# A change to a kernel

A Trainium2 kernel in raw Bass. Each change is traced through the code before it is run; then its result is given, and at the end why.

## The inputs

From the reference program:

~~~python
kernel_name = 'mk_decoder_postln_d1_seqx_r4_542f23'
~~~

The reference program's inputs, by name, type and shape:

~~~text
x: float32 [8, 512, 256]
ctx_1024: float32 [8, 512, 256]
L0_attn_Wqkv: float32 [256, 768]
L0_attn_Wout: float32 [256, 256]
L0_xattn_w_q: float32 [256, 256]
L0_xattn_b_q: float32 [256]
L0_xattn_w_k: float32 [256, 256]
L0_xattn_b_k: float32 [256]
L0_xattn_w_v: float32 [256, 256]
L0_xattn_b_v: float32 [256]
L0_xattn_w_o: float32 [256, 256]
L0_xattn_b_o: float32 [256]
L0_ffn_gate_w: float32 [8, 256]
L0_ffn_we_gate: float32 [8, 256, 256]
L0_ffn_we_up: float32 [8, 256, 256]
L0_ffn_we_down: float32 [8, 256, 256]
L0_ffn_ws_gate: float32 [512, 256]
L0_ffn_ws_up: float32 [512, 256]
L0_ffn_ws_down: float32 [256, 512]
~~~

## The kernel

This version passes the check below. Parts that the changes do not touch are left out, as marked.

~~~python
import concourse.bass as bass
from concourse import mybir
from contextlib import ExitStack
from dataclasses import dataclass, field
import numpy as np
F32 = mybir.dt.float32
F32R = mybir.dt.float32r
ALU = mybir.AluOpType
ACT = mybir.ActivationFunctionType
AX = mybir.AxisListType
P = 128
B, T, D = 8, 512, 256
H, HD = 16, 16
TT = T // P
FC = D // P
HG = 4
NG = H // HG
HM = H // FC
NSC, RING = 3, 4
# ... lines 20 to 27 left out
SIDE = 64
NPROD = 3 * HD
HI, LO = 0, 1
SLOTS = 4
# ... lines 32 to 34 left out
SELF, CROSS = 0, 1
# ... lines 36 to 68 left out
C5 = {
# ... lines 70 to 72 left out
    12: [("xt", 0, 7)], 13: [("nm1", 0, 6)], 14: [("xt", 1, 7)], 15: [("cq", 0, 7)],
}
C6 = {
    0: [("ck", 0, 7)], 1: [("nm1", 1, 6), ("ot1", 0, 5)], 2: [("ot1", 1, 5), ("cq", 1, 7)],
    3: [("ot1", 2, 5), ("ck", 1, 7)], 4: [("ot1", 3, 5), ("cv", 0, 7)], 5: [("nm1", 2, 6), ("cv", 1, 7)], 7: [("nt1", 0, 5)],
# ... lines 78 to 87 stand in the diff
SPLIT = ("q", "k", "ck", "cq", "xt", "nt0", "nt1", "nm0", "nm1", "x", "c")
def exists(b):
    return not isinstance(b, int) or 0 <= b < B
# ... lines 91 to 93 left out
class Half:
# ... lines 95 to 119 left out
    def ring_users(self):
        users = []
        for s in range(STEPS):
            turn = self.maxima(s)
# ... lines 124 to 130 left out
    def owners(self):
        last = self.before.owners() if self.before else [None] * RING
# ... lines 133 to 145 left out
    return kind in PER and kind not in ("x", "c")
def job_at(kind):
    return NM_AT if kind in ("nm0", "nm1") else JOB_AT
# ... lines 149 to 155 left out
        before = (CROSS, b - 3) if exists(b - 3) else (SELF, b - 1)
    else:
        before = (SELF, b + LAG) if exists(b + LAG) else (CROSS, b - 1)
    return alive(before)
def values_room(inst):
    return 2 if isinstance(inst[1], int) and inst in ((SELF, 1), (CROSS, B - 2)) else inst[0]
# ... lines 162 to 165 left out
def first(k, before=None):
    cur, nxt, prv = alive((SELF, k)), alive((CROSS, k - 2)), alive((CROSS, k - 3))
    return Half("first", shifted(TASKS[FIRST], k), before, cur, nxt, prv, alive((SELF, k - 1)), prv,
                k=k, loads={2: [("x", k + 1), ("xin", k)]}, cross={1: (k - 2, 0), 6: (k - 2, 1)},
                stacks=stacks_of(cur, nxt, prv), result={14: k - 3}, clear=k)
def second(k, before=None):
# ... lines 172 to 174 left out
def before_loop():
    lead = first(-1)
    lead.loads, lead.clear = {0: [("x", 0)]}, None
    own = second(-1, lead)
    own.loads = {8: [("x", 1)]}
    own.table = {**own.table, 11: [("x", 0, 1)], 15: [("q", 0, 1)]}
    s0, s1, s2, c0 = (SELF, 0), (SELF, 1), (SELF, 2), (CROSS, 0)
    own0 = Half("own0", S0, own, s0, s1, None, None, None, loads={2: [("xin", 0), ("x", 2)]}, own={3: (1, 0), 7: (1, 1)},
                stacks=stacks_of(s0, s1, None), clear=0)
    own1 = Half("own1", S1, own0, s1, s2, s0, None, s0, loads={2: [("c", 0)], 11: [("xin", 1)]}, own={3: (2, 0), 7: (2, 1)},
                stacks=stacks_of(s1, s2, s0), clear=1)
    own2 = Half("own2", S2, own1, s2, c0, s1, s0, s1, loads={2: [("x", 3)], 11: [("xin", 2)]}, cross={1: (0, 0), 6: (0, 1)},
                stacks=stacks_of(s2, c0, s1), clear=2)
# ... lines 188 to 190 left out
def behind_loop():
    s7, c4, c5, c6, c7 = (SELF, B - 1), (CROSS, B - 4), (CROSS, B - 3), (CROSS, B - 2), (CROSS, B - 1)
    seventh = first(B - 1, second(B - 2))
    seventh.table = {**seventh.table, **shifted(S7, B - 1)}
# ... lines 195 to 203 stand in the diff
    return b * PER[kind] + n + 1
def upto_x1b(b):
    return b * (TT + 1) + TT
def wait_alone(eng, s, value, met, least):
# ... lines 208 to 245 stand in the diff
        mv = sb("mv", [P, TT, 2])
        rstd = sb("rstd", [P, TT, 1])
# ... lines 248 to 254 left out
        x2_rows = x2[0:B * T, :].rearrange("(i t p) d -> i p t d", t=TT, p=P)
        raw_w = [sem("raw_w0"), sem("raw_w1")]
        w_hi, w_ready, consts = sem("w_hi"), sem("w_ready"), sem("consts")
        consts_dma = sem("consts_dma")
        in_sem = {n: sem(f"{n}_in") for n in ("x", "c", "xin")}
        job_done = {k: sem(f"{k}_done") for k in PER if k not in ("x", "c")}
        read = {k: sem(f"{k}_read") for k in job_done}
        hi_done = {k: sem(f"{k}_hi") for k in SPLIT}
        lo_done = {k: sem(f"{k}_lo") if k in ("q", "k", "x", "c") else read[k] for k in SPLIT}
        sin_done = {k: sem(f"{k}_sin") for k in ("q", "k")}
        roped = {k: sem(f"{k}_roped") for k in ("q", "k")}
        self_out = [sem(f"self_out{m}") for m in range(FC)]
        cross_out = [sem(f"cross_out{m}") for m in range(FC)]
        stack_in = [[sem(f"stack_in{a}{g}") for g in range(NG)] for a in range(2)]
        smax_done, max_done, st_done, exp_done, pv_done, oev_done = (
            [sem(f"{n}{a}") for a in range(2)] for n in ("smax", "max", "st", "exp", "pv", "oev"))
# ... lines 271 to 277 stand in the diff
                half(h)
            with eng.Fori(3, B - 1) as k:
                half(first(k, second(k - 1)))
                half(second(k, first(k)))
            for h in behind_loop():
# ... lines 283 to 288 stand in the diff
        def place_of(n):
            g, u, i = n // (HG * TT), n // TT % HG, n % TT
# ... lines 291 to 296 left out
        def _(sp):
            for a in (SELF, CROSS):
                sp.dma_start(staged_w(a), w_att[:, :, columns(a)]).then_inc(raw_w[a], 16)
            sp.dma_start(trig[:, :, :], tables).then_inc(consts_dma, 16)
            sp.dma_start(bcol[:, :, :], b_cols).then_inc(consts_dma, 16)
            sp.dma_start(bo[:, :], bo_rows).then_inc(consts_dma, 16)
            def mrows(a, b, g):
                sp.wait_ge(read[f"nm{a}"], upto(f"nm{a}", b, g))
                for part in (HI, LO):
                    for par in range(2):
                        row, of = SIDE * par + NPROD + part, slice(2 * TT * par, 2 * TT * par + 2 * TT)
# ... lines 308 to 310 left out
            def stack(inst, before, g):
# ... lines 312 to 319 left out
                for r, (qp, kp) in enumerate(((HI, HI), (HI, LO), (LO, HI))):
                    for s, part in ((0, qp), (1, kp)):
                        src = (hbm_cross if a else hbm_self)[m, rows, 2 * s + part, :]
                        for par in range(2):
                            row = SIDE * par + HD * r
                            sp.dma_start(qk[row:row + HD, s, 2 * g:2 * g + 2, :].bitcast(F32),
                                         src.rearrange("(h y d) t -> y d h t", y=2, d=HD)[par]).then_inc(stack_in[a][g], 16)
            def stacked(a, b, m):
                if isinstance(b, int) and b:
                    for g in (2 * m, 2 * m + 1):
# ... lines 330 to 337 stand in the diff
                        sp.wait_ge(lo_done["x"], upto("x", b - 1, 0))
                    sp.dma_start(raw[:, :, :], xT[b, :, :, :]).then_inc(in_sem["x"], 16)
                elif name == "c":
                    if exists(b + LAG):
                        wait_alone(sp, lo_done["x"], upto("x", b + LAG, 0), consts_dma, 48)
                    else:
                        sp.wait_ge(lo_done["c"], upto("c", b - 1, 0))
                    sp.dma_start(raw[:, :, :], cT[b, :, :, :]).then_inc(in_sem["c"], 16)
                else:
                    if exists(b - 1):
                        wait_alone(sp, read["w0"], upto("w0", b - 1, 1), consts_dma, 48)
                    sp.dma_start(xin[:, :, :], x[b, :, :, :]).then_inc(in_sem["xin"], 16)
            def half(h):
# ... lines 351 to 354 left out
                for s in range(STEPS):
# ... lines 356 to 372 left out
                    if s == 10 and h.clear is not None:
                        sp.dma_start(shares[h.clear, :, :, :], zeros[:, :].unsqueeze(1).to_broadcast([P, CLEAR, ROW])) \
                            .then_inc(cleared, 16)
                        for rows in spare_rows:
                            sp.dma_start(rows[h.clear, :, :, :],
                                         zeros[0:SPARE_P, 0:D].unsqueeze(1).to_broadcast([SPARE_P, SPARE_A, D])) \
                                .then_inc(cleared, 16)
                    if s in h.result and exists(h.result[s]):
                        b = h.result[s]
                        wait_alone(sp, ln_done[CROSS], b * TT + TT, consts_dma, 48)
                        sp.dma_start(x2_rows[b, :, :, :], res[:, :, :]).then_inc(x2_out, 16)
# ... lines 384 to 390 stand in the diff
            nc.gpsimd.memset(ident[:, :], 0.0).then_inc(consts, 1)
            pool.wait_ge(consts, 1)
# ... lines 393 to 403 left out
            def split_lo(kind, b, n, out, value, high):
                pool.wait_ge(hi_done[kind], upto(kind, b, n))
                nc.gpsimd.tensor_tensor(out, value, high.bitcast(F32), ALU.subtract).then_inc(lo_done[kind], 1)
            def half(h):
                for s in range(STEPS):
                    for kind, n, b in h.table.get(s, []):
                        if kind in ("q", "k"):
                            c = 0 if kind == "q" else 1
                            pool.wait_ge(read[kind], upto(kind, b, n))
                            nc.gpsimd.tensor_tensor(rot[:, c, :], rot[:, c, :], trig[:, 1, :], ALU.mult) \
                                .then_inc(sin_done[kind], 1)
                            pool.wait_ge(sin_done[kind], upto(kind, b, n))
                            nc.gpsimd.tensor_tensor(cosq[:, c, :], cosq[:, c, :], rot[:, c, :], ALU.add) \
                                .then_inc(roped[kind], 1)
                        if kind in ("qf", "kf"):
                            c = 0 if kind == "qf" else 1
# ... lines 420 to 426 stand in the diff
                            pool.wait_ge(mv_done[a], b * TT + 2 * n + 2)
                            nc.gpsimd.tensor_tensor(rstd[:, at, :], mv[:, at, 1:2], eps[:, at, :], ALU.add) \
# ... lines 429 to 451 left out
        def _(act):
# ... lines 453 to 459 left out
            def split_hi(kind, b, n, out, value, bias=None):
                if kind in job_done and kind not in ("q", "k"):
                    act.wait_ge(job_done[kind], upto(kind, b, n))
                if bias is None:
                    ins = nc.scalar.activation(out, value, ACT.Copy)
                else:
                    ins = nc.scalar.activation(out, value, ACT.Identity, bias=bias)
                ins.then_inc(hi_done[kind], 1)
# ... lines 468 to 485 left out
            def task(kind, n, b, slot):
# ... lines 487 to 494 left out
                if kind in ("v", "cv"):
# ... lines 496 to 500 left out
                    act.wait_ge(job_done[kind], upto(kind, b, n))
                    nc.scalar.activation(va[:, room, 2 * n:2 * n + 2, :, 0:HD],
                                         bank(slot).rearrange("p (t h d) -> p t h d", t=2, h=H),
                                         ACT.Copy).then_inc(read[kind], 1)
                if kind == "x":
# ... lines 506 to 512 stand in the diff
                if kind in ("ln0", "ln1"):
                    normalize(kind, n, b)
                if kind == "ck":
                    stage_free(b, n)
                    split_hi(kind, b, n, stage[:, n, 2, :], bank(slot), bcol[:, 1, n:n + 1])
                if kind == "cq":
                    stage_free(b, n)
                    split_hi(kind, b, n, stage[:, n, 0, :], bank(slot), bcol[:, 0, n:n + 1])
                if kind == "nt1":
                    room_free((CROSS, b))
                    split_hi(kind, b, n, nf[:, HI, n, :], bank(slot), bcol[:, 2, n:n + 1])
# ... lines 524 to 530 stand in the diff
                a = int(kind[2])
                if a == SELF and n == 0:
                    wait_done(act, job_done["xt"], "xt", b - 1, 1)
                    if exists(b - 1):
                        act.wait_ge(x1b_done, upto_x1b(b - 1))
# ... lines 536 to 575 left out
        def _(dve):
# ... lines 577 to 583 left out
            def split_lo(kind, b, n, out, high, value, bias=None):
                dve.wait_ge(hi_done[kind], upto(kind, b, n))
                if bias is None:
                    ins = nc.vector.tensor_tensor(out, value, high.bitcast(F32), ALU.subtract)
                else:
                    ins = nc.vector.scalar_tensor_tensor(out=out, in0=value, scalar=bias, in1=high.bitcast(F32),
                                                         op0=ALU.add, op1=ALU.subtract)
                ins.then_inc(read[kind], 1)
            def maximum(inst, before, n, slot):
                (a, b), g = inst, n // (HG * TT)
                par, pair, c = place_of(n)
# ... lines 595 to 603 left out
            def task(kind, n, b, slot):
                if kind in ("q", "k"):
# ... lines 606 to 614 left out
                    dve.wait_ge(job_done[kind], upto(kind, b, n))
                    nc.vector.tensor_tensor(cosq[:, c, :], bank(slot), trig[:, 0, :], ALU.mult)
                    nc.vector.stream_shuffle(rot[:, c, :], bank(slot), [p ^ 1 for p in range(32)]) \
                        .then_inc(read[kind], 1)
                if kind == "ck":
                    split_lo(kind, b, n, stage[:, n, 3, :], stage[:, n, 2, :], bank(slot), bcol[:, 1, n:n + 1])
                if kind == "cq":
                    split_lo(kind, b, n, stage[:, n, 1, :], stage[:, n, 0, :], bank(slot), bcol[:, 0, n:n + 1])
                if kind == "nt0":
# ... lines 624 to 630 stand in the diff
                             bank(slot)[0:HG * TT, 0:P])
                if kind in ("ot0", "ot1"):
                    a = int(kind[2])
                    heads = bank(slot).rearrange("p (h e) -> p h e", h=H)
                    if n == 0:
                        before = previous((a, b))
                        if before:
                            dve.wait_ge(job_done[f"nt{before[0]}"], upto(f"nt{before[0]}", before[1], 1))
                    dve.wait_ge(job_done[kind], upto(kind, b, n))
                    nc.vector.reciprocal(rden[:, n, :], heads[:, :, HD]).then_inc(rden_done[a], 1)
                    dve.wait_ge(rden_done[a], upto(kind, b, n))
# ... lines 642 to 647 left out
                        dve.wait_ge(in_sem["xin"], b * 16 + 16)
# ... lines 649 to 666 left out
            def half(h):
                slots = h.slots
                for s in range(STEPS):
                    turn = h.maxima(s)
# ... lines 671 to 683 left out
        def _(pe):
# ... lines 685 to 713 left out
            def turn(n, slot, src):
                for t in range(TT):
                    ins = nc.tensor.transpose(bank(slot)[:, P * t:P * t + P], src[:, t, P * n:P * n + P], ident[:, :])
                return ins
            def job(kind, n, b, slot):
# ... lines 719 to 724 left out
                elif kind == "cq":
                    pe.wait_ge(lo_done["xt"], upto("xt", b, 1))
                    ins = by_feature(kind, n, slot, xg)
                elif kind in ("ot0", "ot1"):
                    pe.wait_ge(oev_done[int(kind[2])], b * NG + NG)
                    for g in range(NG):
                        ins = nc.tensor.transpose(bank(slot)[:, P * g:P * g + P], ot[:, g, P * n:P * n + P], ident[:, :])
                elif kind in ("nt0", "nt1"):
                    a = kind[2]
                    pe.wait_ge(read[f"ot{a}"], upto(f"ot{a}", b, TT - 1))
                    ins = turn(n, slot, on)
                elif kind in ("w0", "w1"):
# ... lines 737 to 742 stand in the diff
                else:
                    a = int(kind[2])
                    pe.wait_ge(max_done[a], b * NMAX + (n + 1) * HG * TT)
                    ins = nc.tensor.transpose(bank(slot)[0:HG * TT, 0:P], nm[:, n % 2, :], ident[:, :])
                ins.then_inc(job_done[kind], 1)
            def scores_max(inst, n, slot):
                (a, b), g = inst, n // (HG * TT)
                par, pair, c = place_of(n)
# ... lines 751 to 784 left out
            def half(h):
# ... lines 786 to 795 left out
                for s in range(STEPS):
                    turn = h.maxima(s)
# ... lines 798 to 812 left out
NE = 8
NSHARED = 2
EXPERTS = list(range(NE, NE + NSHARED)) + list(range(NE))
NX = len(EXPERTS)
I = 256
# ... lines 818 to 822 left out
NCH = CAP // CH
# ... lines 824 to 836 left out
HELD = 3
EARLY = 2
JOBS = [(i, 0) for i in range(B)] + [(i, 1) for i in range(B - EARLY, B)] + [(i, 1) for i in range(B - EARLY)]
LATE = B + EARLY
MARGIN = 4
MOMENTS_AT = {(12, 0): 0, (12, 1): 1, (13, 0): 2, (13, 1): 3, (14, 0): 4, (15, 0): 5, (15, 1): 6}
# ... lines 843 to 856 stand in the diff
        before = sb("before", [P, P], BF16)
# ... lines 858 to 862 left out
        warm = sb("warm", [P, 2, B])
# ... lines 864 to 870 stand in the diff
        ym = sb("ym", [P, MARGIN, TT, D])
# ... lines 872 to 880 left out
        scat = sb("scat", [P, HELD, 2, TT], U32)
        sel = sb("sel", [P, TT + 1, NE], BF16)
        carry = sb("carry", [P, 1, NE])
        xs = sb("xs", [P, NCH, CT, ROW])
        cw = sb("cw", [P, KEPT, CT, 1])
# ... lines 886 to 895 stand in the diff
        ps_dn = ctx.enter_context(nc.psum_tensor("ps_dn", [P, 2, T], F32))
        ps_t = ctx.enter_context(nc.psum_tensor("ps_t", [P, 2, T], F32))
        logits = ps_t[:, 1, 0:TT * NE].rearrange("p (t e) -> p t e", t=TT)
        counts = ps_t[:, 1, P:P + (TT + 1) * NE].rearrange("p (t e) -> p t e", e=NE)
        w_in = [sem("w_in0"), sem("w_in1")]
        wg_in, idx_in = sem("wg_in"), sem("idx_in")
        w_hi, w_lo, consts, ready = sem("we_hi"), sem("we_lo"), sem("consts2"), sem("ready")
        x_in = [sem(f"x2_in{q}") for q in range(HELD)]
        xt_done, xhi_done, xlo_done = sem("xt2_done"), sem("xhi_done"), sem("xlo_done")
        logits_done, shift_done, exp_done, step_done, cnt_done = (
            sem("logits_done"), sem("shift_done"), sem("rexp_done"), sem("step_done"), sem("cnt_done"))
        gu_done, silu_done, h_done, hhi_done, hlo_done = (
            sem("gu_done"), sem("silu_done"), sem("h_done"), sem("hhi_done"), sem("hlo_done"))
        dn_done, ym_done = sem("dn_done"), sem("ym_done")
        sums_out = [sem("sums_out0"), sem("sums_out1")]
        scattered = [sem(f"scattered{q}") for q in range(HELD)]
        xs_in = [sem(f"xs_in{c}") for c in range(NCH)]
        picked = sem("picked")
        added = [sem(f"added{c}") for c in range(NCH)]
        even_in = [sem(f"even_in{s}") for s in range(3)]
        odd_in = [sem(f"odd_in{n}") for n in range(HELD)]
# ... lines 917 to 923 stand in the diff
            if not (isinstance(value, int) and value <= 0):
                eng.wait_ge(s, value)
        def by_pairs(eng, count, body, unit=1):
# ... lines 927 to 950 left out
        def split_next(kk, j):
# ... lines 952 to 955 left out
            par = (j // NCH + 1) % 2
            return n, par, (kk + 1 if par else kk + 2) + 1
        even_rows = sums[0:TOKENS, :].rearrange("(i t p) d -> i p t d", t=TT, p=P)
        odd_rows = x2[0:TOKENS, :].rearrange("(i t p) d -> i p t d", t=TT, p=P)
        @block.sync
        def _(sp):
            def load_block(i):
                sp.dma_start(xin[:, i % HELD, :, 0:D], odd_rows[i]).then_inc(x_in[i % HELD], 16)
# ... lines 964 to 984 stand in the diff
                    load_weights(i + 3, EXPERTS[i + 3])
            def load_chunk(g, c):
                sp.dma_start(xs[:, c, :, :], slots_x[g]).then_inc(xs_in[c], 16)
            for i in range(B - HELD, B):
                sp.wait_ge(scattered[i % HELD], PER_BLOCK * (i // HELD + 1))
# ... lines 990 to 1030 left out
        def _(pool):
# ... lines 1032 to 1036 left out
            nc.gpsimd.memset(xin[:, :, :, D:ROW], 0.0).then_inc(consts, 1)
# ... lines 1038 to 1042 left out
                                    base=0, pattern=[[1, P]], channel_multiplier=-1).then_inc(consts, 1)
            pool.wait_ge(consts, 9)
            rows_x = slots_x.rearrange("g p t d -> (g p t) d")
            for i in range(B):
                q = i % HELD
                pool.wait_ge(step_done, (i + 1) * ROUTE_STEPS)
                for t in range(TT):
                    for c in range(2):
                        nc.gpsimd.indirect_dma_start(
                            rows_x, bass.IndirectOffsetOnAxis(ap=scat[:, q, c, t:t + 1], axis=0), xin[:, q, t, :],
# ... lines 1053 to 1087 left out
                nc.gpsimd.tensor_tensor(shift[:, q, :, :], shift[:, q, :, :], rstd[:, q, :, :], ALU.mult) \
                    .then_inc(rstd_done, 1)
# ... lines 1090 to 1103 stand in the diff
            def scores(i):
                act.wait_ge(shift_done, i + 1)
# ... lines 1106 to 1113 left out
            def h_hi(j, c):
# ... lines 1115 to 1120 left out
                nc.scalar.activation(hf[:, j % 2, HI, c, :], h[:, c, :], ACT.Copy).then_inc(hhi_done, 1)
            def keep(j):
                for pair in range(2):
                    act.wait_ge(dn_done, of_job(j, pair))
                    if pair == 0 and MARGIN <= j < B + MARGIN:
# ... lines 1126 to 1143 stand in the diff
                h_hi(i, 1)
                if i + 1 < B:
# ... lines 1146 to 1171 left out
            def chunk(kk, j):
# ... lines 1173 to 1188 left out
                if nxt:
                    n, par, loaded = nxt
# ... lines 1191 to 1210 left out
                        norm(NORM_AT[j, c])
            for n in range(6, B):
# ... lines 1213 to 1221 stand in the diff
                dve.wait_ge(w_hi, n + 2)
                nc.vector.tensor_tensor(weights[at][:, LO, :, :, :].rearrange("p a f i -> p (a f i)"),
                                        wraw[:, par, :, :, :].rearrange("p a f i -> p (a f i)"),
# ... lines 1225 to 1236 stand in the diff
            mx, total_e, inv, top1, j1, top2, j2, den = (r4[:, k, :, :] for k in range(8))
            shifted, e, s, eq, cand, rest, pos, past, weight = (r32[:, k, :, :] for k in range(9))
# ... lines 1239 to 1307 left out
            def h_lo(j, c):
                dve.wait_ge(hhi_done, of_job(j, c))
                nc.vector.tensor_tensor(hf[:, j % 2, LO, c, :], h[:, c, :], hf[:, j % 2, HI, c, :].bitcast(F32),
# ... lines 1311 to 1320 stand in the diff
                product(i, 1)
                h_lo(i, 1)
                place(i)
                if 1 <= i < 4:
                    split_lo(i, i % 2, i)
# ... lines 1326 to 1348 left out
            def chunk(kk, j):
# ... lines 1350 to 1361 left out
                if nxt:
                    n, par, loaded = nxt
# ... lines 1364 to 1396 left out
        def _(pe):
# ... lines 1398 to 1403 left out
                                               stop=(n == len(pairs) - 1 and k == len(parts) - 1))
                return ins
# ... lines 1406 to 1412 stand in the diff
                ins.then_inc(xt_done, 1)
            def count(i):
                pe.wait_ge(step_done, i * ROUTE_STEPS + SELECTED)
                nc.tensor.matmul(counts[:, :, :], before[:, :], sel[:, :, :], start=True, stop=False)
                for d in range(1, TT + 1):
                    ins = nc.tensor.matmul(counts[:, d:, :], ones[:, :], sel[:, 0:TT + 1 - d, :], start=False,
                                           stop=(d == TT))
                ins.then_inc(cnt_done, 1)
            def gate_up(j, c):
                i, n = JOBS[j]
                for kind in range(2):
                    read = h_done if kind else silu_done
# ... lines 1425 to 1431 left out
            def down(j):
                i, n = JOBS[j]
                pe.wait_ge(hlo_done, of_job(j, IC - 1))
                for pair in range(2):
                    if j == LATE:
                        pe.wait_ge(ym_done, out_of_chunk(CHUNKS - 2 + pair, CT - 1))
                    else:
                        if j > B + MARGIN:
                            pe.wait_ge(total_done, 2 * (j - 1 - B) + pair + 1)
                        else:
                            after(pe, ym_done, out_of_job(j - 1, pair) if j else 0)
                    for half in range(2):
                        t = P * (2 * pair + half)
                        ins = products(ps_dn[:, pair, D * half:D * half + D],
                                       [(lambda a, c=c: hf[:, j % 2, a, c, t:t + P], lambda b, c=c: weights[n][:, b, 2, c, :])
# ... lines 1447 to 1473 stand in the diff
            def chunk_turn(g, p, c, e):
                pe.wait_ge(xs_in[c], 16 * (e + 1))
                if is_chunk(g - 2):
                    pe.wait_ge(xlo_done, TURNS + g - 1)
                else:
                    pe.wait_ge(xlo_done, TURNS)
# ... lines 1480 to 1527 left out
            down(NJ - 1)
# ... lines 1529 to 1539 stand in the diff
        return np.ascontiguousarray(a.reshape(a.shape[0], TT, P, D).transpose(0, 2, 1, 3))
    def by_feature(a):
        return np.ascontiguousarray(a.transpose(0, 2, 1).reshape(a.shape[0], FC, P, T).transpose(0, 2, 1, 3))
# ... lines 1543 to 1554 left out
    w_moe = np.ascontiguousarray(np.stack([gate, up, down], axis=1).reshape(NX, 3, FC, P, I).transpose(0, 3, 1, 2, 4))
# ... lines 1556 to 1568 left out
def kernel(**inputs):
# ... lines 1570 to 1575 left out
    scratch = {n: nc.dram_tensor(n, s, F32, kind="Internal").ap() for n, s in SCRATCH.items()}
# ... lines 1577 to 1580 left out
~~~

## The check

Each version is built for the chip and then run in the instruction-level simulator with its race detector on. The run must end, and the outputs must be finite and agree with the reference within bounds. A version can fail by a data race, a semaphore race, a deadlock, NaN or inf, wrong values, a read of memory that it has not written, or a refusal by the build. The simulator fills memory that was never written with NaN and refuses most reads of bytes that still belong to an earlier tile.

## Change 1, to the kernel above

~~~diff
--- before.py
+++ after.py
@@ -78,10 +78,12 @@
     8: [("nt1", 1, 5)], 9: [("nm1", 3, 6), ("w1", 0, 5)], 10: [("w1", 1, 5)], 11: [("ln1", 0, 5)], 12: [("ln1", 1, 5)],
     13: [("nm1", 0, 7)], 14: [("x1b", 0, 7)],
 }
+AHEAD = 3
 C7 = {
-    1: [("nm1", 1, 7), ("ot1", 0, 6)], 2: [("ot1", 1, 6)], 3: [("ot1", 2, 6)], 4: [("ot1", 3, 6)], 5: [("nm1", 2, 7)],
-    7: [("nt1", 0, 6)], 8: [("nt1", 1, 6)], 9: [("nm1", 3, 7), ("w1", 0, 6)], 10: [("w1", 1, 6)], 11: [("ln1", 0, 6)], 12: [("ln1", 1, 6)],
-    14: [("x1b", 0, 8)],
+    0: [("c", 0, B)], 1: [("nm1", 1, 7), ("ot1", 0, 6)], 2: [("ot1", 1, 6)], 3: [("ot1", 2, 6)], 4: [("ot1", 3, 6)],
+    5: [("nm1", 2, 7), ("c", 0, B + 1)], 6: [("xt", 0, B), ("c", 0, B + 2)], 7: [("nt1", 0, 6)], 8: [("nt1", 1, 6)],
+    9: [("nm1", 3, 7), ("w1", 0, 6)], 10: [("w1", 1, 6)], 11: [("xt", 1, B), ("ln1", 0, 6)], 12: [("xt", 0, B + 1), ("ln1", 1, 6)],
+    13: [("xt", 1, B + 1)], 14: [("xt", 0, B + 2), ("x1b", 0, 8)], 15: [("xt", 1, B + 2)],
 }
 PER = {"q": 2, "k": 2, "v": 2, "ck": 2, "cv": 2, "xt": 2, "cq": 2, "nt0": 2, "nt1": 2, "w0": 2, "w1": 2,
        "ot0": TT, "ot1": TT, "nm0": NG, "nm1": NG, "x": 1, "c": 1}
@@ -195,9 +197,10 @@
     seventh.loads[2].append(("c", B - 2))
     fifth = Half("cross5", C5, seventh, c5, c6, s7, c4, s7, loads={2: [("c", B - 1)]}, cross={1: (B - 2, 0), 6: (B - 2, 1)},
                  stacks=stacks_of(c5, c6, s7))
-    sixth = Half("cross6", C6, fifth, c6, c7, c5, s7, c5, cross={1: (B - 1, 0), 6: (B - 1, 1)},
+    sixth = Half("cross6", C6, fifth, c6, c7, c5, s7, c5, loads={9: [("ahead", 0)], 12: [("ahead", 1), ("ahead", 2)]},
+                 cross={1: (B - 1, 0), 6: (B - 1, 1)},
                  stacks=stacks_of(c6, c7, c5), result={14: B - 3})
-    last = Half("cross7", C7, sixth, c7, None, c6, c5, c6, stacks={0: (c7, c6, 3)}, result={14: B - 2})
+    last = Half("cross7", C7, sixth, c7, None, c6, c5, c6, loads={0: [("ahead", 3)]}, stacks={0: (c7, c6, 3)}, result={14: B - 2})
     post = Half("post", shifted(TASKS[FIRST], B + 2), last, None, None, c7, c6, c7, result={14: B - 1})
     return [seventh, fifth, sixth, last, post]
 def upto(kind, b, n):
@@ -208,38 +211,40 @@
     value = value if isinstance(value, int) else eng.snap(eng.to_reg(value))
     eng.wait_ge(met, least)
     eng.wait_ge(s, value)
-def attention_phase(nc, x, xT, cT, w_att, tables, b_cols, bo_rows, x2, hbm_self, hbm_cross, slots_x, sums):
+def attention_phase(nc, x, xT, cT, w_att, tables, b_cols, bo_rows, x2, hbm_self, hbm_cross, slots_x, sums,
+                    w_first, x2_out, rooms):
+    expert_rooms, block_rooms, raw_rooms = rooms
     with ExitStack() as ctx:
         def sb(name, shape, dt=F32):
             return ctx.enter_context(nc.sbuf_tensor(name, shape, dt))
         def sem(name):
             return ctx.enter_context(nc.semaphore(name))
+        stage = sb("stage", [P, FC, SLOTS, T], F32R)
+        nf = sb("nf", [P, 2, FC, T], F32R)
+        ot = sb("ot", [P, NG, T])
+        x1 = sb("x1", [P, TT, D])
+        xf = sb("xf", [P, 2, FC, T], F32R)
+        cf = sb("cf", [P, 2, FC, T], F32R)
+        xg = sb("xg", [P, 2, FC, T], F32R)
+        qk = sb("qk", [P, 2, H // 2, T], F32R)
+        on = sb("on", [P, TT, D])
+        res = sb("res", [P, TT, D])
+        raw = sb("raw", [P, FC, T])
+        cosq = sb("cosq", [P, 2, T])
         w = sb("w", [P, 2, FC, NW], F32R)
         ident = sb("ident", [P, P])
         trig = sb("trig", [P, 2, T])
         bcol = sb("bcol", [P, 3, FC])
         bo = sb("bo", [P, D])
         xin = sb("xin", [P, TT, D])
-        raw = sb("raw", [P, FC, T])
-        xf = sb("xf", [P, 2, FC, T], F32R)
-        cf = sb("cf", [P, 2, FC, T], F32R)
-        nf = sb("nf", [P, 2, FC, T], F32R)
-        xg = sb("xg", [P, 2, FC, T], F32R)
-        ot = sb("ot", [P, NG, T])
-        on = sb("on", [P, TT, D])
-        res = sb("res", [P, TT, D])
         rot = res[:, :, :].rearrange("p (a u) d -> p a (u d)", a=2)
-        cosq = sb("cosq", [P, 2, T])
         shift = sb("shift1", [P, TT, 1])
         mone = sb("mone1", [P, TT, 1])
-        stage = sb("stage", [P, FC, SLOTS, T], F32R)
-        qk = sb("qk", [P, 2, H // 2, T], F32R)
         va = sb("va", [P, 3, TT, H, 2 * HD])
         prob = sb("prob", [P, 2, HG, T])
         nm = sb("nm", [P, 2, HG * TT])
         mst = sb("mst", [HG * TT, 2, 2, P], F32R)
         rden = sb("rden", [P, TT, H])
-        x1 = sb("x1", [P, TT, D])
         x1b = sb("x1b", [P, TT, D])
         x1c = sb("x1c", [P, TT, D])
         st6 = sb("st6", [P, TT, 6])
@@ -271,7 +276,7 @@
         mrow_in = [[sem(f"mrow_in{a}{g}") for g in range(2)] for a in range(2)]
         rden_done, stat_done, mv_done, var_done, rstd_done, ln_done = (
             [sem(f"{n}{a}") for a in range(2)] for n in ("rden", "stat", "mv", "var", "rstd", "ln"))
-        x1b_done, x2_out, cleared = sem("x1b_done"), sem("x2_out"), sem("cleared")
+        x1b_done, cleared = sem("x1b_done"), sem("cleared")
         block = ctx.enter_context(nc.Block())
         def every_period(eng, half):
             for h in before_loop():
@@ -283,6 +288,10 @@
                 half(h)
         def bank(slot):
             return ps_ring[:, slot, :]
+        def is_ahead(b):
+            return isinstance(b, int) and b >= B
+        def rows_ahead(i):
+            return (xin[:, :, :], trig[:, :, :].rearrange("p a (u d) -> p (a u) d", d=D), x1[:, :, :])[i]
         def wait_done(eng, s, kind, b, n):
             if exists(b):
                 eng.wait_ge(s, upto(kind, b, n))
@@ -330,8 +339,27 @@
                         sp.wait_ge(stack_in[a][g], b * 192)
             spare_rows = [rows[B * T:, :].rearrange("(k p a) d -> k p a d", k=B, p=SPARE_P) for rows in (sums, x2)]
             shares = slots_x.rearrange("g p t d -> (g p t) d").rearrange("(k p a) d -> k p a d", k=B, p=P)
+            def load_ahead(n):
+                if n == 0:
+                    sp.wait_ge(lo_done["c"], upto("c", B - 1, 0))
+                    sp.wait_ge(lo_done["k"], upto("k", B - 1, 1))
+                    sp.wait_ge(lo_done["q"], upto("q", B - 1, 1))
+                    sp.dma_start(raw_rooms[:, 0, :, :, :], w_first).then_inc(in_sem["c"], 16)
+                else:
+                    if n == 1:
+                        sp.wait_ge(read["w0"], upto("w0", B - 1, 1))
+                        sp.wait_ge(x2_out, AHEAD * 16)
+                    if n == 2:
+                        sp.wait_ge(roped["k"], upto("k", B - 1, 1))
+                        sp.wait_ge(roped["q"], upto("q", B - 1, 1))
+                    if n == 3:
+                        sp.wait_ge(x1b_done, upto_x1b(B - 1))
+                        sp.wait_ge(job_done["xt"], upto("xt", B - 1, 1))
+                    sp.dma_start(rows_ahead(n - 1), x2_rows[n - 1, :, :, :]).then_inc(in_sem["xin"], 16)
             def load(name, b):
-                if name == "x":
+                if name == "ahead":
+                    load_ahead(b)
+                elif name == "x":
                     if exists(b - 3):
                         wait_alone(sp, lo_done["c"], upto("c", b - 3, 0), consts_dma, 48)
                     elif b:
@@ -384,7 +412,7 @@
                     if s in h.stacks and h.stacks[s][0]:
                         stack(*h.stacks[s])
             every_period(sp, half)
-            sp.wait_ge(x2_out, B * 16)
+            sp.wait_ge(x2_out, (B - 1) * 16)
             sp.wait_ge(cleared, 3 * B * 16)
         @block.gpsimd
         def _(pool):
@@ -420,7 +448,10 @@
                             split_lo(kind[0], b, n, stage[:, n, 2 * c + LO, :], cosq[:, c, :], stage[:, n, 2 * c, :])
                         if kind == "x":
                             split_lo("x", b, 0, xf[:, LO, :, :], raw[:, :, :], xf[:, HI, :, :])
-                        if kind == "c":
+                        if kind == "c" and is_ahead(b):
+                            split_lo("c", b, 0, expert_rooms[:, 0, LO, b - B, :, :], raw_rooms[:, 0, b - B, :, :],
+                                     expert_rooms[:, 0, HI, b - B, :, :])
+                        elif kind == "c":
                             split_lo("c", b, 0, cf[:, LO, :, :], raw[:, :, :], cf[:, HI, :, :])
                         if kind in ("w0", "w1"):
                             a, at = int(kind[1]), slice(2 * n, 2 * n + 2)
@@ -506,7 +537,12 @@
                     act.wait_ge(in_sem["x"], b * 16 + 16)
                     wait_done(act, job_done["v"], "v", b - 1, 1)
                     split_hi("x", b, 0, xf[:, HI, :, :], raw[:, :, :])
-                if kind == "c":
+                if kind == "c" and is_ahead(b):
+                    act.wait_ge(in_sem["c"], B * 16 + 16)
+                    for m in range(FC):
+                        act.wait_ge(cross_out[m], B * 16)
+                    split_hi("c", b, 0, expert_rooms[:, 0, HI, b - B, :, :], raw_rooms[:, 0, b - B, :, :])
+                elif kind == "c":
                     act.wait_ge(in_sem["c"], b * 16 + 16)
                     wait_done(act, job_done["cv"], "cv", b - 1, 1)
                     split_hi("c", b, 0, cf[:, HI, :, :], raw[:, :, :])
@@ -524,7 +560,7 @@
                 if kind == "nt0":
                     room_free((SELF, b))
                     split_hi(kind, b, n, nf[:, HI, n, :], bank(slot))
-                if kind == "xt":
+                if kind == "xt" and not is_ahead(b):
                     wait_done(act, job_done["cq"], "cq", b - 1, 1)
                     split_hi(kind, b, n, xg[:, HI, n, :], bank(slot))
             def normalize(kind, n, b):
@@ -624,7 +660,13 @@
                     split_lo(kind, b, n, nf[:, LO, n, :], nf[:, HI, n, :], bank(slot))
                 if kind == "nt1":
                     split_lo(kind, b, n, nf[:, LO, n, :], nf[:, HI, n, :], bank(slot), bcol[:, 2, n:n + 1])
-                if kind == "xt":
+                if kind == "xt" and is_ahead(b):
+                    for of in ("v", "cv", "cq"):
+                        dve.wait_ge(job_done[of], upto(of, B - 1, 1))
+                    dve.wait_ge(job_done[kind], upto(kind, b, n))
+                    nc.vector.tensor_copy(block_rooms[:, b - B, HI, n, :], bank(slot)).then_inc(hi_done[kind], 1)
+                    split_lo(kind, b, n, block_rooms[:, b - B, LO, n, :], block_rooms[:, b - B, HI, n, :], bank(slot))
+                elif kind == "xt":
                     split_lo(kind, b, n, xg[:, LO, n, :], xg[:, HI, n, :], bank(slot))
                 if kind in ("nm0", "nm1"):
                     split_lo(kind, b, n, mst[:, n % 2, LO, :], mst[:, n % 2, HI, :],
@@ -737,6 +779,9 @@
                     a = kind[1]
                     pe.wait_ge(lo_done[f"nt{a}"], upto(f"nt{a}", b, 1))
                     ins = by_token(kind, n, slot, nf)
+                elif kind == "xt" and is_ahead(b):
+                    pe.wait_ge(in_sem["xin"], (b + 1) * 16)
+                    ins = turn(n, slot, rows_ahead(b - B))
                 elif kind == "xt":
                     pe.wait_ge(ln_done[SELF], b * TT + TT)
                     ins = turn(n, slot, x1)
@@ -843,14 +888,21 @@
 NORM_AT = {(12, 1): 0, (13, 0): 1, (13, 1): 2, (14, 0): 3, (14, 1): 4, (15, 1): 5}
 SPARE_P = 32
 SPARE_A = CAP // (B * SPARE_P)
-def moe_phase(nc, x2, slots_x, sums, w_moe, w_gate, index, numbers, out):
+ROOMS = {"we": [3, 2, 3, FC, I], "x2f": [B, 2, FC, T], "weraw": [2, 3, FC, I]}
+def rooms_ahead(nc):
+    with ExitStack() as ctx:
+        return [ctx.enter_context(nc.sbuf_tensor(name, [P] + ROOMS[name], F32 if name == "weraw" else F32R)) for name in ROOMS]
+def moe_phase(nc, x2, slots_x, sums, w_moe, w_gate, index, numbers, out, x2_out, rooms):
     with ExitStack() as ctx:
         def sb(name, shape, dt=F32):
             return ctx.enter_context(nc.sbuf_tensor(name, shape, dt))
+        expert_rooms, xf, wraw = rooms
+        sums_room = sb("totals", [P, 9, TT, D])
+        for name in ("x2f", "weraw"):
+            sb("held_" + name, [P] + ROOMS[name])
         def sem(name):
             return ctx.enter_context(nc.semaphore(name))
         w1 = sb("we1", [P, 2, 3, FC, I], F32R)
-        wraw = sb("weraw", [P, 2, 3, FC, I])
         wg = sb("wg", [P, 2, FC, NE], F32R)
         wgraw = sb("wgraw", [P, FC, NE])
         ident = sb("ident2", [P, P])
@@ -864,7 +916,6 @@
         xin = sb("x2in", [P, HELD, TT, ROW])
         tok = sb("tok", [P, TT, 1])
         spare = sb("spare", [P, NCH, CT, 1])
-        xf = sb("x2f", [P, B, 2, FC, T], F32R)
         sg = sb("sg", [P, 2, T])
         h = sb("h", [P, 2, T])
         hf = sb("hf", [P, 2, 2, IC, T], F32R)
@@ -886,10 +937,8 @@
         extra = sb("extra", [P, CT, 1])
         dest = sb("dest", [P, KEPT, CT], U32)
         ys = sb("ys", [P, NCH, CT, D])
-        with nc.sbuf_tensor("we", [P, 3, 2, 3, FC, I], F32R) as shared_room:
-            w0, w2, w3 = (shared_room[:, k, :, :, :, :] for k in range(3))
+        w0, w2, w3 = (expert_rooms[:, k, :, :, :, :] for k in range(3))
         weights = (w0, w1[:, :, :, :, :], w2, w3)
-        sums_room = sb("totals", [P, 9, TT, D])
         def total(n):
             return sums_room[:, n, :, :]
         ps_gu = ctx.enter_context(nc.psum_tensor("ps_gu", [P, 4, T], F32))
@@ -917,7 +966,7 @@
         both_done, total_done, moments_done, rstd_done, norm_done = (
             sem("both_done"), sem("total_done"), sem("moments_done"), sem("rstd2d"), sem("norm_done"))
         out_done = sem("out_done")
-        TURNS, NJ = B * FC, len(JOBS)
+        TURNS, NJ = (B - AHEAD) * FC, len(JOBS)
         PER_BLOCK = 16 * 2 * TT
         block = ctx.enter_context(nc.Block())
         def after(eng, s, value):
@@ -964,21 +1013,21 @@
             def load_weights(n, expert):
                 sp.dma_start(wraw[:, n % 2, :, :, :], w_moe[expert]).then_inc(w_in[n % 2], 16)
             sp.dma_start(wgraw[:, :, :], w_gate).then_inc(wg_in, 16)
-            load_block(0)
-            load_weights(0, EXPERTS[0])
             sp.dma_start(idx[:, :, :, :], index).then_inc(idx_in, 16)
             sp.dma_start(tok[:, :, :], numbers[:, 0:TT, :]).then_inc(idx_in, 16)
             sp.dma_start(spare[:, :, :, :].rearrange("p c t o -> p (c t) o"), numbers[:, TT:, :]).then_inc(idx_in, 16)
+            load_block(0)
+            load_weights(1, EXPERTS[1])
             load_block(1)
-            load_weights(1, EXPERTS[1])
             load_block(2)
-            sp.wait_ge(w_lo, 1)
             load_weights(2, EXPERTS[2])
             for i in range(B):
                 sp.wait_ge(ym_done, out_of_job(i, 1))
                 sp.dma_start(even_rows[i], ym[:, i % MARGIN, :, :]).then_inc(sums_out[i % 2], 16)
                 if i + HELD < B:
                     sp.wait_ge(scattered[i % HELD], PER_BLOCK * (i // HELD + 1))
+                    if i + HELD == B - 1:
+                        sp.wait_ge(x2_out, B * 16)
                     load_block(i + HELD)
                 if i < 3:
                     sp.wait_ge(w_lo, i + 2)
@@ -1090,14 +1139,14 @@
         @block.scalar
         def _(act):
             act.wait_ge(wg_in, 16)
-            nc.scalar.activation(wg[:, HI, :, :], wgraw[:, :, :], ACT.Copy).then_inc(w_hi, 1)
+            nc.scalar.activation(wg[:, HI, :, :], wgraw[:, :, :], ACT.Copy).then_inc(w_hi, 2)
             def split_hi(at, par, loaded):
-                act.wait_ge(w_in[par], 16 * loaded)
+                act.wait_ge(w_in[par], 16 * (loaded - 1 + par))
                 nc.scalar.activation(weights[at][:, HI, :, :, :].rearrange("p a f i -> p (a f i)"),
                                      wraw[:, par, :, :, :].rearrange("p a f i -> p (a f i)"),
                                      ACT.Copy).then_inc(w_hi, 1)
             def x_hi(i, f):
-                act.wait_ge(xt_done, i * FC + f + 1)
+                act.wait_ge(xt_done, (i - AHEAD) * FC + f + 1)
                 nc.scalar.activation(xf[:, i, HI, f, :], ps_t[:, 0, :], ACT.Copy).then_inc(xhi_done, 1)
             def table(function, i):
                 nc.scalar.activation(warm[:, int(function == ACT.Exp), i:i + 1], eps[:, 0, :], function)
@@ -1126,18 +1175,15 @@
                         act.wait_ge(sums_out[j % 2], 16 * ((j - MARGIN) // 2 + 1))
                     nc.scalar.activation(ym[:, j % MARGIN, 2 * pair:2 * pair + 2, :].rearrange("p t d -> p (t d)"),
                                          ps_dn[:, pair, :], ACT.Copy).then_inc(ym_done, 1)
-            for f in range(FC):
-                x_hi(0, f)
-            split_hi(0, 0, 1)
             act.wait_ge(consts, 9)
             table(ACT.Exp, 0)
             scores(0)
             table(ACT.Silu, 0)
             for i in range(B):
-                if i + 1 < B:
+                if AHEAD <= i + 1 < B:
                     x_hi(i + 1, 0)
                 gate(i, 0)
-                if i + 1 < B:
+                if AHEAD <= i + 1 < B:
                     x_hi(i + 1, 1)
                 h_hi(i, 0)
                 gate(i, 1)
@@ -1213,9 +1259,9 @@
                 norm(n)
         @block.vector
         def _(dve):
-            nc.vector.memset(sel[:, TT, :], 0.0)
+            nc.vector.memset(sel[:, TT, :], 0.0).then_inc(w_lo, 1)
             nc.vector.memset(carry[:, :, :], 0.0).then_inc(ready, 1)
-            dve.wait_ge(w_hi, 1)
+            dve.wait_ge(w_hi, 2)
             nc.vector.tensor_tensor(wg[:, LO, :, :], wgraw[:, :, :], wg[:, HI, :, :].bitcast(F32), ALU.subtract) \
                 .then_inc(ready, 1)
             def split_lo(at, par, n):
@@ -1225,12 +1271,9 @@
                                         weights[at][:, HI, :, :, :].rearrange("p a f i -> p (a f i)").bitcast(F32),
                                         ALU.subtract).then_inc(w_lo, 1)
             def x_lo(i, f):
-                dve.wait_ge(xhi_done, i * FC + f + 1)
+                dve.wait_ge(xhi_done, (i - AHEAD) * FC + f + 1)
                 nc.vector.tensor_tensor(xf[:, i, LO, f, :], ps_t[:, 0, :], xf[:, i, HI, f, :].bitcast(F32),
                                         ALU.subtract).then_inc(xlo_done, 1)
-            for f in range(FC):
-                x_lo(0, f)
-            split_lo(0, 0, 0)
             dve.wait_ge(ready, 2)
             dve.wait_ge(idx_in, 48)
             v = nc.vector
@@ -1311,10 +1354,10 @@
                                         ALU.subtract).then_inc(hlo_done, 1)
             choose(0)
             for i in range(B):
-                if i + 1 < B:
+                if AHEAD <= i + 1 < B:
                     x_lo(i + 1, 0)
                 product(i, 0)
-                if i + 1 < B:
+                if AHEAD <= i + 1 < B:
                     x_lo(i + 1, 1)
                 h_lo(i, 0)
                 take_counts(i)
@@ -1406,7 +1449,7 @@
             def turn(i, f):
                 if f == 0:
                     pe.wait_ge(x_in[i % HELD], 16 * (i // HELD + 1))
-                after(pe, xlo_done, i * FC + f)
+                after(pe, xlo_done, (i - AHEAD) * FC + f)
                 for t in range(TT):
                     ins = nc.tensor.transpose(ps_t[:, 0, P * t:P * t + P], xin[:, i % HELD, t, P * f:P * f + P],
                                               ident[:, :])
@@ -1447,27 +1490,26 @@
                                         for c in range(IC)])
                     ins.then_inc(dn_done, 1)
             def score(i):
-                pe.wait_ge(xlo_done, i * FC + FC)
+                after(pe, xlo_done, (i - AHEAD) * FC + FC)
                 after(pe, ready, i + 2)
                 for t in range(TT):
                     ins = products(logits[:, t, :],
                                    [(lambda a, f=f, t=t: xf[:, i, a, f, P * t:P * t + P], lambda b, f=f: wg[:, b, f, :])
                                     for f in range(FC)])
                 ins.then_inc(logits_done, 1)
-            for f in range(FC):
-                turn(0, f)
             pe.wait_ge(ready, 2)
             score(0)
             for i in range(B):
-                if i + 1 < B:
+                if AHEAD <= i + 1 < B:
                     turn(i + 1, 0)
-                if i == 0:
-                    pe.wait_ge(w_lo, 1)
                 gate_up(i, 0)
-                count(i)
-                if i + 1 < B:
+                if i:
+                    count(i)
+                if AHEAD <= i + 1 < B:
                     turn(i + 1, 1)
                 gate_up(i, 1)
+                if i == 0:
+                    count(i)
                 if i + 1 < B:
                     score(i + 1)
                     down(i)
@@ -1529,11 +1571,15 @@
 SCRATCH = {"x2": [TOKENS + CAP, D], "hbm_self": [FC, P, SLOTS, T], "hbm_cross": [FC, P, SLOTS, T],
            "slots_x": [CHUNKS, P, CT, ROW], "sums": [TOKENS + CAP, D]}
 def program(nc, ap, scratch, out):
+    with ExitStack() as ctx:
+        x2_out, rooms = ctx.enter_context(nc.semaphore("x2_out")), rooms_ahead(nc)
+        phases(nc, ap, scratch, out, x2_out, rooms)
+def phases(nc, ap, scratch, out, x2_out, rooms):
     attention_phase(nc, ap["x"], ap["xT"], ap["cT"], ap["w_att"], ap["tables"], ap["b_cols"], ap["bo_rows"],
                     scratch["x2"], scratch["hbm_self"], scratch["hbm_cross"], scratch["slots_x"],
-                    scratch["sums"])
+                    scratch["sums"], ap["w_moe"][EXPERTS[0]], x2_out, rooms)
     moe_phase(nc, scratch["x2"], scratch["slots_x"], scratch["sums"], ap["w_moe"], ap["w_gate"], ap["index"],
-              ap["numbers"], out)
+              ap["numbers"], out, x2_out, rooms)
 def layout(inp):
     f = {k: np.asarray(v) for k, v in inp.items()}
     def by_token(a):
~~~

### Trace

1. Hunks in order.
- C7 gains tasks `("c",0,B..B+2)` and `("xt",0/1,B..B+2)`.
- Halves `sixth` and `last` gain loads `("ahead",0..3)`.
- The attention buffers are reordered, and `x2_out` and `rooms` come from outside.
- `is_ahead`, `rows_ahead` and `load_ahead` are new. They use `in_sem["c"]`, `in_sem["xin"]`, `xin`, `trig`, `x1` and `raw_rooms`.
- SP's final wait drops to `(B - 1) * 16`.
- Pool and ScalarE split expert 0 into `expert_rooms`. VectorE copies and splits `xt` into `block_rooms`. PE transposes `rows_ahead`.
- In the second phase `sums_room`, `held_x2f` and `held_weraw` are placed first. `TURNS` shrinks, `turn`, `x_hi` and `x_lo` run only for blocks 3 to 7, `w_hi` and `w_lo` are re-based, and `count(0)` moves.

2. Do the rooms overlay what is meant? Bytes per partition: `we` = 3·2·3·2·256·4 = 36864, `x2f` = 8·8192 = 65536, `weraw` = 12288. Attention: `stage` 0–16384, `nf` to 24576, `ot` to 32768, `x1` to 36864, `xf` to 45056, `cf` to 53248, `xg` to 61440, `qk` to 94208, `on` to 98304, `res` to 102400, `raw` to 106496, `cosq` to 110592. So `x2f` blocks 0, 1, 2 are exactly `xf`, `cf`, `xg`, and block 7 is `on`+`res`. `weraw` half 0 is `raw` plus `cosq[:,0]`. In the second phase `totals` is 9·4096 = 36864, so the later offsets agree.

3. Is expert 0 safely loaded and split? `load_ahead(0)` waits `lo_done` of c, k and q for B-1, which closes the readers of `raw` and `cosq`. `in_sem["c"]` has B·16 from the c loads, and ScalarE waits `B * 16 + 16`, the one new DMA. Room 0 is bytes 0–12288 inside `stage`, and `act.wait_ge(cross_out[m], B * 16)` for both m covers the outgoing copies. Pool's low half waits `hi_done["c"]`, counts 9, 10, 11. This place is ordered.

4. Are block rooms free before VectorE writes? `dve.wait_ge(job_done[of], ...)` for v, cv and cq at B-1 covers the PE readers of `xf`, `cf` and `xg`; matmuls complete in program order. The high copy increments `hi_done["xt"]`, now from VectorE; ScalarE's last increment precedes it, because cq of B-1 waited `lo_done["xt"]`. The low split waits the new `hi_done`. The operands, PSUM and SBUF, suit VectorE. Ring slots for index 8 to 10 depend on left-out lines.

5. Which increments meet PE's waits on the ahead rows? PE: `pe.wait_ge(in_sem["xin"], (b + 1) * 16)`, so 144 for block 0, 160 for block 1, 176 for block 2. The ordinary loads end at 128. SP at step 12 of `sixth`:
- n = 1 waits `read["w0"]` and `x2_out >= 48`, then issues into `xin`, +16.
- n = 2 waits only `roped["k"]` and `roped["q"]` of B-1, reached long before, then issues into `trig`, +16.
- n = 3, at step 0 of `last`, waits `x1b_done` and `job_done["xt"]` of B-1, then issues into `x1`, +16.

Does anything wait for the first DMA before the second is issued? None of these lines names `in_sem["xin"]`, and no PE or VectorE progress on block 0 is among the conditions. Two, possibly three, DMAs are therefore in flight on one semaphore.

The Trainium skill's DMA page says a DMA runs on up to 16 engines that finish independently and the semaphore counts them, that completion is not FIFO per issuing engine, and that a wait for 16·(k+1) can pass before DMA k has landed when DMA k+1's early completions fill the count. Here 144 = 128 + 16 can be reached by, say, 10 from the `xin` load and 6 from the `trig` load. Unless an earlier wait of PE already covers both loads, PE would then transpose `xin` with rows missing. Under the same condition the wait at 160 has the same defect once n = 3 is in flight; only 176 is a full total. That would be a wait which different increments can meet.

6. Does the code elsewhere avoid that? `cleared` is awaited only at its full total, `consts_dma` at 48, and the expert phase gives each in-flight block its own `x_in[q]`. The new use differs from all of these, so the finding stands.

7. `x2_out >= 48` for rows 0 to 2: result DMAs share `res`; whether each waits for the previous one before `res` is rewritten lies in left-out lines. By step 12 results 0 to 4 have been issued, so the wait can be met; it does not hang.

8. The shortened final wait: result 7 may still read `res` after the phase. `res` lies in `x2f` block 7, first written by `x_hi(7, 0)`. That follows `turn(7)`, which waits `x_in[1]`, whose load at i = 4 waits `x2_out, B * 16`. Rows 0 to 6 need only 7·16. Closed.

9. Weights: `w_hi` starts at 2 and `w_lo` at 1 through the memset. Expert 1 is loaded in half 1 and expert 2 in half 0; `16 * (loaded - 1 + par)` gives 16 for both, then 32 for expert 3. SP's `w_lo >= i + 2` at i = 0 means expert 1 is split before half 1 is refilled. Counts agree. An increment of 2 on a ScalarE instruction departs from the skill's "compute semaphores by 1"; no printed line shows a refusal.

10. Removed turns 0 to 2 also remove `pe.wait_ge(x_in[i % HELD], ...)` for those blocks. Who now waits before `xin[:, q, t, :]` is scattered? Pool waits only `step_done`, which follows routing. `score(i)` for i < 3 now has `after(pe, xlo_done, ≤0)`, no wait. Before, the order came through `turn`. Among printed lines nothing orders `load_block(0..2)` before the scatter's read. A wait might stand in left-out VectorE lines (`choose`, `place`), so this is a second, less settled fault: a data race in the later phase.

11. `count(0)` after `gate_up(0, 1)`: VectorE's `take_counts(0)` precedes `product(0, 1)`, and PE needs nothing from that product if `gate_up(0, 1)` only frees earlier slots; those lines are left out. No cycle is shown.

12. Weighing: the shared `in_sem["xin"]` is met first, in the attention phase, and rests on printed lines alone. The missing `x_in` wait before the scatter comes later, as a data race. The forecast is a semaphore race on PE's wait for 144, with the data race as the next candidate.

Verdict before the run: it fails with a semaphore race (chance of passing: 10 in 100).

### Result

The version failed with a data race.

~~~text
RaceCondition: Single-core race (core 0)
READ(x2in) without proper synchronization with prior op WRITE(x2in) that updates x2_in0 to 16, but this READ only waited on x2_in0 >= 0. Both are SDMA packets (numbered per (queue, engine) ring, over the whole run, in the order their producers registered them): prior is packets on HWDGE queue of SP (qSPDynamicHW) engines 0,1,2,3,4,5,6,7,8,9,10,11,12,13,14,15 (#1125 on engine 0); current is packets on SWDGE queue 0 (qPoolDynamic) engines 0,1,2,3,4,5,6,7,8,9,10,11,12,13,14,15 (#0 on engine 0): different DMA queues, and nothing but a waited semaphore orders packets across queues. Remedy: wait the [cut]
Prior Instruction I-11861 :  SP DMACopy out=[dt.float32@x2in_set:[[3264, 128], [272, 4], [1, 256]]] in=[dt.float32@x2_set:[[256, 128], [32768, 4], [1, 256]]] queue=qSPDynamicHW mode=Copy oob_is_err=True cce_op=AluOpType.bypass single_packet=False ant_dge_precooked=True  update:S[x2_in0]+=16
Current Instruction I-12275 :  PL DMACopy out=[dt.float32@slots_x_set:[[272, 10240], [1, 272]]] in=[dt.float32@x2in_set:[[3264, 128], [1, 272]], dt.uint32@scat_set:[[24, 128], [1, 1]], R[Pool_val_10239_12273]] queue=qPoolDynamic mode=Copy oob_is_err=False cce_op=AluOpType.bypass single_packet=False ant_dge_precooked=False  update:S[scattered0]+=16
~~~

## Trying a fix

Step 10: Pool's scatter I-12275 read `x2in` at `x2_in0 >= 0`; `load_block(0)`, I-11861, raises it to 16. The remedy is cut. Pool must wait on `x_in[q]` beside the scatter. For step 5's overlapping ahead loads, unreported, SP can wait before each issue.

~~~diff
--- before.py
+++ after.py
@@ -356,4 +356,5 @@
                         sp.wait_ge(x1b_done, upto_x1b(B - 1))
                         sp.wait_ge(job_done["xt"], upto("xt", B - 1, 1))
+                    sp.wait_ge(in_sem["xin"], (B + n - 1) * 16)
                     sp.dma_start(rows_ahead(n - 1), x2_rows[n - 1, :, :, :]).then_inc(in_sem["xin"], 16)
             def load(name, b):
@@ -1095,4 +1096,5 @@
             for i in range(B):
                 q = i % HELD
+                pool.wait_ge(x_in[q], 16 * (i // HELD + 1))
                 pool.wait_ge(step_done, (i + 1) * ROUTE_STEPS)
                 for t in range(TT):
~~~

Pool now waits 16, 32 or 48 on the block's own semaphore. The next load into that slot waits `scattered`, so it cannot fill the count early. SP's waits for 128, 144 and 160 depend only on loads already issued, so they add no cycle and leave one ahead load in flight. No memory or semaphore is added. The remaining risk is a later fault that the first race hid, in routing, weights or the phase boundary. Chance of passing: 77 in 100.

The patched version passed the check.

The run confirms that the two waits together pass; nothing ran on a chip. Pool's wait cures the race. For blocks 3 to 7 it repeats what `turn` implies. "Pool must wait" is too narrow: a wait on `x_in` before PE's `score(i)` would serve as well. SP's waits give up the overlap of loads 1 to 3. "One ahead load in flight" overlooks load 0, which raises `in_sem["c"]`.

## Why change 1 failed

Before the change PE's `turn(0, 0)` waited on `x_in`, and its transposes fed `x_hi`, `x_lo`, `score` and the routing, so Pool's `pool.wait_ge(step_done, ...)` implied the load. Now `after(pe, xlo_done, (i - AHEAD) * FC + FC)` gets -4 at i = 0, and `step_done` says nothing about the load into `xin`. The Trainium skill's DMA page decides it: only a waited full completion count orders such DMAs. A chip could scatter stale rows.

The trace in hindsight. Step 10 had the real fault but ranked it second, because a wait "might stand in left-out VectorE lines"; the printed `pool.wait_ge(step_done, ...)` and the vanished PE wait carried the case.

Step 12 ranked step 5's shared `in_sem["xin"]` first and forecast a semaphore race; that forecast was wrong. The arithmetic of step 5 (144, 160, 176) holds, and in the failing version no printed line orders the first ahead load's completion before the second's issue. Yet that version's run reached the later phase and reported no semaphore race. The patched version orders those loads, so its pass does not show whether the checker would have accepted them. On a chip, two DMAs in flight on one semaphore remain a hazard where a wait counts only the earlier one and nothing else has shown that one complete; a wait for the full total is sound.

Step 6 claimed that the code elsewhere avoids such sharing, but it left out `sums_out[i % 2]`. SP's stores of blocks i and i + 2 raise the same semaphore, no printed line waits for the first before the second is issued, and `keep` waits for `16 * ((j - MARGIN) // 2 + 1)`. The kernel that passed before the change already has a wait of that kind, so the comparison proved nothing about the checker.

To carry over. When a change removes a stage that waited for a load, list every other reader of the loaded buffer, here a DMA that carries the same rows onward, and check that each still has a wait that implies the load.
